# A change to a kernel

A Trainium2 kernel in raw Bass. Each change is traced through the code before it is run; then its result is given, and at the end why.

## The inputs

From the reference program:

~~~python
kernel_name = 'mk_adaln_attn_ffn_d1_seqx_r4_c42ec9'
~~~

The reference program's inputs, by name, type and shape:

~~~text
x: float32 [128, 64, 256]
cond_512: float32 [128, 128]
L0_cond_weight: float32 [256, 256]
L0_cond_bias: float32 [256]
L0_cond_affine_w: float32 [256, 128]
L0_cond_affine_b: float32 [256]
L0_attn_norm_g: float32 [256]
L0_attn_norm_b: float32 [256]
L0_attn_Wq: float32 [256, 1024]
L0_attn_Wkv: float32 [256, 2048]
L0_attn_q_scale: float32 [64]
L0_attn_k_scale: float32 [64]
L0_attn_null_kv: float32 [16, 4, 64]
L0_attn_Wout: float32 [1024, 256]
L0_cond2_k_aff_w: float32 [256, 128]
L0_cond2_k_aff_b: float32 [256]
L0_cond2_k_w: float32 [256, 256]
L0_cond2_k_b: float32 [256]
L0_cond2_o_aff_w: float32 [256, 128]
L0_cond2_o_aff_b: float32 [256]
L0_cond2_o_w: float32 [256, 256]
L0_cond2_o_b: float32 [256]
L0_ffn_signatures_raw: float32 [64, 256]
L0_ffn_knot_values: float32 [8]
L0_ffn_temperature: float32 [1]
L0_ffn_compress_w1: float32 [256, 64]
L0_ffn_compress_b1: float32 [64]
L0_ffn_compress_w2: float32 [64, 2]
L0_ffn_compress_b2: float32 [2]
L0_ffn_spline_w1: float32 [64, 2, 16]
L0_ffn_spline_b1: float32 [64, 16]
L0_ffn_spline_w2: float32 [64, 16, 1]
L0_ffn_spline_b2: float32 [64, 1]
L0_ffn_directions: float32 [64, 256]
L0_ffn_norm_gamma: float32 [256]
L0_ffn_norm_beta: float32 [256]
L0_ffn_output_scale: float32 [1]
~~~

## The kernel

This version passes the check below. Parts that the changes do not touch are left out, as marked.

~~~python
import concourse.bass as bass
from concourse import mybir
from contextlib import ExitStack
def adaln_attention_ffn(nc: bass.Bass, A: dict, out: bass.AP):
    f32, bf16 = mybir.dt.float32, mybir.dt.bfloat16
    ALU, ACT, AX = mybir.AluOpType, mybir.ActivationFunctionType, mybir.AxisListType.X
    NB, L, C = A["x"].shape
    P = 128
    BT = P // L
    T = NB * L // P
    CK = C // P
    H, DH = 16, 64
# ... lines 13 to 17 left out
    INNER = H * DH
# ... lines 19 to 21 left out
    QG = 4
    DP = 32
    NT, NC = 64, 8
    TPC = NT // NC
    KN = 8
    GRID = 16
    CH = 64
    NS = NC + NT
    GATH = 2 * GRID + GRID + GRID + 1 + C
# ... lines 31 to 33 left out
    with ctx:
        def sb(name, shape, dt=f32):
            return ctx.enter_context(nc.sbuf_tensor(name, shape, dt))
        sems = {}
        def S(name):
            if name not in sems:
                sems[name] = ctx.enter_context(nc.semaphore(name))
            return sems[name]
        def wait(eng, name, t, by=1):
            eng.wait_ge(S(name), (t + 1) * by)
        def wait_part(eng, name, t, k, of):
            eng.wait_ge(S(name), t * of + k)
        def wait_before(eng, name, t, back=1, by=1):
            if isinstance(t, int) and t < back:
                return
            eng.wait_ge(S(name), (t + 1 - back) * by)
        def wait_dma(eng, name, t, p):
            eng.wait_ge(S(name + "_even" * (not p) + "_odd" * p), (t - p) * 8 + 16)
        def wait_dma_before(eng, name, t, p):
            if isinstance(t, int) and t < 2:
                return
            eng.wait_ge(S(name + "_even" * (not p) + "_odd" * p), (t - p) * 8)
        def D(name, p):
            return S(name + "_even" * (not p) + "_odd" * p)
        ident = sb("ident", [P, P])
# ... lines 59 to 68 left out
        wsc = sb("wsc", [P, CK, NS + CH])
# ... lines 70 to 75 left out
        xin = sb("xin", [P, 2, C])
# ... lines 77 to 80 left out
        sq = sb("sq", [P, INNER])
        kn = sb("kn", [P, INNER])
        qn = sb("qn", [P, INNER])
# ... lines 84 to 88 left out
        on = sb("on", [P, INNER])
# ... lines 90 to 101 left out
        nrg = sb("nrg", [P, 2, H])
        rn = sb("rn", [P, 2, H])
        mhalf = sb("mhalf", [P, H])
        eps = sb("eps", [P, 1])
        pad = sb("pad", [P, 1])
# ... lines 107 to 110 left out
        x1 = sb("x1", [P, 2, C])
# ... lines 112 to 116 left out
        kT = sb("kT", [P, QG, P])
        E = sb("E", [P, QG, QG, P])
        ET = sb("ET", [P, QG, QG, P])
        mx2 = sb("mx2", [P, QG, QG])
# ... lines 121 to 133 stand in the diff
        pb = ctx.enter_context(nc.psum_tensor("pb", [P, 512], f32))
# ... lines 135 to 141 stand in the diff
            return dram[bass.ds(t, 1), :, :].rearrange(
                "o (g k) (h d) -> (o k h) g d", k=TG, h=H)
        def plain(dram, t):
            return dram[bass.ds(t, 1), :, :].rearrange("o p c -> (o p) c")
        def bc(ap, axis, n):
            u = ap.unsqueeze(axis)
            shape = list(u.shape)
            shape[axis] = n
            return u.broadcast_to(shape)
        def two(bank, lo):
            return bank[:, lo:lo + C].rearrange("p (k q) -> p k q", k=CK)
# ... lines 153 to 155 left out
        w2 = ET[:, :, :, :].rearrange("p a b c -> p (a b c)")[:, 0:3 * CK * C].rearrange(
# ... lines 157 to 173 left out
        dnw = oT[:, :, :].rearrange("p a b -> p (a b)")[:, 0:3 * CK * NB].rearrange(
# ... lines 175 to 181 stand in the diff
                sp.dma_start(dst, src).then_inc(S("weights"), 16)
                n[0] += 1
# ... lines 184 to 199 left out
            ld(wv[:, :, :], A["Wv"].rearrange("(k p) n -> p k n", p=P))
            ld(wout[:, :, :], A["L0_attn_Wout"].rearrange("(r p) n -> p r n", p=P))
# ... lines 202 to 442 stand in the diff
        block = ctx.enter_context(nc.Block())
        @block.sync
        def _(sp):
# ... lines 446 to 449 left out
            def step(i, p):
                if live(i, 4):
                    t = i - 4
                    wait(sp, "o2_done", t)
# ... lines 454 to 473 stand in the diff
                    sp.dma_start(plain(x1d, t), x1[:, 1 - p, :]).then_inc(D("x1_out", 1 - p), 16)
# ... lines 475 to 483 stand in the diff
            pe.wait_ge(S("weights"), 16 * LOADS)
# ... lines 485 to 516 left out
            def to_T(dst, src):
                for k in range(CK):
                    last = nc.tensor.transpose(dst[:, k, :], src[:, k * P:(k + 1) * P], ident[:, :])
                return last
# ... lines 521 to 534 left out
            yTsf = yTs[:, :, :, :].rearrange("p k b l -> p k (b l)")
# ... lines 536 to 543 stand in the diff
                    mm(pc[:, :], identb[:, :], offs, start=True, stop=False, skip_group_check=True)
                    for q in range(QG):
                        z = kT[g4 * DP:g4 * DP + DM, q, :]
                        last = mm(pc[:, q * P:(q + 1) * P], z, z, start=False, stop=(q == QG - 1),
                                  skip_group_check=True)
                    last.then_inc(S("gram"), 1)
                def e_T(g4):
# ... lines 551 to 555 left out
                    for q in range(QG):
                        last = nc.tensor.transpose(pc[:, q * P:(q + 1) * P], E[:, g4, q, :], ident[:, :])
                    last.then_inc(S("eT"), 1)
# ... lines 559 to 564 stand in the diff
                        wait_part(pe, "qT_done", i - 1, 1, 2)
                    to_T(two(pa[:, 0, :], 0), xin[:, p, :]).then_inc(S("xT"), 1)
                if o:
                    wait_part(pe, "et_done", to, QG, QG)
                    for q in range(QG):
                        for g4 in range(QG):
                            last = mm(pc[g4 * DP:(g4 + 1) * DP, q * P:(q + 1) * P],
# ... lines 572 to 577 stand in the diff
                    wait_before(pe, "x1_done", ta)
# ... lines 579 to 589 left out
                if a:
                    wait(pe, "xm_done", i)
# ... lines 592 to 598 stand in the diff
                    wait_dma(pe, "v2_in", tc, 1 - p)
# ... lines 600 to 650 left out
                if a:
                    wait(pe, "xnT_done", i)
                    for h in range(2):
                        wait_part(pe, "vbd_done", i, h + 1, 2)
# ... lines 655 to 666 stand in the diff
                if at_:
                    wait(pe, "on_done", ta)
# ... lines 669 to 692 left out
                if d:
# ... lines 694 to 700 stand in the diff
                    wait(pe, "qn_done", i)
                    four(pa[:, 0, :], qn, 0).then_inc(S("qT_mm"), 1)
                if c:
                    e_T(2)
                if a:
                    wait_part(pe, "kbd_done", i, 1, 2)
                    four(pa[:, 1, :], qn, 4).then_inc(S("qT_mm"), 1)
# ... lines 708 to 714 stand in the diff
            act.wait_ge(S("weights"), 16 * LOADS)
            act.wait_ge(S("style_mm"), 1)
            for m, col in enumerate((AB0, AB1, AB2)):
                for k in range(CK):
                    last = fn(sty[:, m, k, :], pa[:, m, k * NB:(k + 1) * NB], ACT.Identity,
                              bias=cols[:, col, k:k + 1], scale=(float(P) ** -0.5 if m == 0 else 1.0))
# ... lines 721 to 723 left out
            for m, w in enumerate((wc, wk2, wo2)):
                fn(w2[:, m, :, :], w[:, :, :], ACT.Square).then_inc(S("squares"), 1)
            act.wait_ge(S("demod_in"), 1)
            fn(drt, dsq, ACT.Sqrt).then_inc(S("demod_sqrt"), 1)
# ... lines 728 to 735 stand in the diff
                    fn(sq[:, cols_], pa[:, 2 - 2 * h, :], ACT.Square)
                    fn((kn if name == "k" else qn)[:, cols_], pa[:, 2 - 2 * h, :], ACT.Copy)\
# ... lines 738 to 751 left out
                def queries(h):
                    wait_part(act, "qT_mm", i, h + 1, 2)
                    fn(qT[:, 4 * h:4 * h + 4, :].rearrange("p r t -> p (r t)"), pa[:, h, :], ACT.Identity,
                       bias=0.0, scale=qks[:, 0:1]).then_inc(S("qT_done"), 1)
                def et(g4):
# ... lines 757 to 775 stand in the diff
                if c:
# ... lines 777 to 817 left out
                    et(0)
# ... lines 819 to 834 stand in the diff
            chain = [0]
            def link(ins):
                chain[0] += 1
                ins.then_inc(S("vector_chain"), 1)
                dve.wait_ge(S("vector_chain"), chain[0])
            for s in range(BT):
                v.memset(kbd[:, s, :, :], 0.0)
            for p in range(2):
# ... lines 843 to 848 stand in the diff
            dve.wait_ge(S("zeros"), 1)
# ... lines 850 to 854 left out
                        last = v.memset(vbd[rows, p, s, :, e, DH:V1], 1.0)
# ... lines 856 to 861 stand in the diff
            link(v.tensor_tensor(sg2, sg1, sig, ALU.subtract))
            link(v.tensor_tensor(wsc[:, :, NC:NS], sig, sg2, ALU.add))
# ... lines 864 to 894 left out
            v.tensor_scalar(qks[:, 0:1], qks[:, 0:1], 8.0, None, ALU.mult).then_inc(S("setup_dve"), 1)
            dve.wait_ge(S("setup_dve"), 1)
            def modulate(dst, src, table, t):
# ... lines 898 to 907 stand in the diff
                    v.tensor_reduce(mx2[:, g4, :], src, AX, ALU.max).then_inc(S("mix_max"), 1)
# ... lines 909 to 922 left out
                def unit(name, n, buf):
                    wait(dve, name + "_rsqrt", i)
                    z = buf[:, :].rearrange("p (h d) -> p h d", d=DH)
                    v.tensor_tensor(z, z, bc(rn[:, n, :], 2, DH), ALU.mult).then_inc(S(name + "n_done"), 1)
# ... lines 927 to 932 stand in the diff
                        .then_inc(S("av_done"), 1)
                if at_:
                    wait(dve, "sim_mm", ta)
# ... lines 936 to 979 left out
                if a:
                    wait(dve, "y_nat", i)
                    v.bn_stats(st6[:, :], pa[:, 1, 0:C]).then_inc(S("y_st6"), 1)
# ... lines 983 to 988 stand in the diff
                    wait(dve, "kxT_mm", tb)
                    modulate(kxd_, two(pb, C), dem[:, 1, :, :], tb).then_inc(S("kx_dem"), 1)
# ... lines 991 to 1014 left out
                if at_:
# ... lines 1016 to 1029 left out
                    v.tensor_tensor(on[:, 12 * DH:].rearrange("p (h d) -> p h d", d=DH), tail[:, :, 0:DH],
                                    bc(rden[:, 12:16], 2, DH), ALU.mult).then_inc(S("on_done"), 1)
                    v.tensor_tensor(pn[:, :, :], pnr[:, :, :], bc(rden[:, :], 2, NN), ALU.mult)\
# ... lines 1033 to 1038 stand in the diff
                if a:
# ... lines 1040 to 1042 left out
                if d:
                    wait(dve, "zT_mm", td)
                    modulate(zd, two(pb, C), dem[:, 2, :, :], td).then_inc(S("z_dem"), 1)
                    wait(dve, "z_dem", td)
                    v.tensor_tensor(zT[:, :, :], zd[:, :, :, :].rearrange("p k b l -> p k (b l)"),
# ... lines 1048 to 1053 stand in the diff
                    v.tensor_tensor(x1[:, 1 - p, :], ps[:, 2, 0:C], x1[:, 1 - p, :], ALU.add)\
                        .then_inc(S("x1_done"), 1)
# ... lines 1056 to 1069 stand in the diff
# ... lines 1070 to 1077 left out
# ... lines 1078 to 1094 stand in the diff
# ... lines 1095 to 1098 left out
    ar = {"x": a["x"], "condT": a["cond_512"].T}
# ... lines 1100 to 1105 left out
    ar["qk_scale"] = np.stack([np.tile(a["L0_attn_q_scale"], 2), np.tile(a["L0_attn_k_scale"], 2)], axis=1)
# ... lines 1107 to 1123 left out
    ar["alibi"] = np.concatenate([np.concatenate([z[:, :, :, :64].reshape(64, 8, 128), z[:, :, :, 64:].reshape(64, 8, 4)],
                                                 axis=2) for z in (table, table[:, :, ::-1])])
# ... lines 1126 to 1135 stand in the diff
                                 a["L0_ffn_spline_w2"].reshape(64, 16), a["L0_ffn_spline_b2"],
# ... lines 1137 to 1147 left out
~~~

## The check

Each version is built for the chip and then run in the instruction-level simulator with its race detector on. The run must end, and the outputs must be finite and agree with the reference within bounds. A version can fail by a data race, a semaphore race, a deadlock, NaN or inf, wrong values, a read of memory that it has not written, or a refusal by the build. The simulator fills memory that was never written with NaN and refuses most reads of bytes that still belong to an earlier tile. The race detector takes semaphore waits and drains, with what follows from them, as order. Queue order serves between TensorE's matmuls and transposes, except in the row-tile case below; on another engine it does not order a compute instruction's write after an earlier compute instruction's read, whatever the distance. It also counts as data races, when nothing orders them, two engines on one PSUM bank and 32-partition quadrant, reads included; two matmuls from different row tiles of one tiling mode into one bank and quadrant; and two Pool instructions in which different Q7 cores both read or both write the same 16 partitions, the cores being counted from each operand's start partition. A wait on an engine's compute instruction covers its earlier compute instructions. Most reads of SBUF or PSUM bytes last written under another tensor's name are refused, padding included.

## Change 1, to the kernel above

~~~diff
--- before.py
+++ after.py
@@ -121,13 +121,12 @@
         av = sb("av", [P, QG, P])
         rd2 = sb("rd2", [P, G])
         o2 = sb("o2", [P, G, DM])
-        on2 = sb("on2", [P, C])
+        on2 = sb("on2", [P, 2, C])
         om = sb("om", [P, CK, BT, L])
         zd = sb("zd", [P, CK, BT, L])
         zT = sb("zT", [P, CK, P])
-        zn = sb("zn", [P, C])
-        SC = sb("SC", [P, T, NS])
-        HPR = sb("HPR", [P, T, CH])
+        zn = sb("zn", [P, 2, C])
+        hT = sb("hT", [CH + 1, 2, P])
         pa = ctx.enter_context(nc.psum_tensor("pa", [P, 3, 512], f32))
         ps = ctx.enter_context(nc.psum_tensor("ps", [P, 3, 512], f32))
         pc = ctx.enter_context(nc.psum_tensor("pc", [P, 512], f32))
@@ -135,7 +134,6 @@
         x1d = nc.dram_tensor("x1d", [T, P, C], f32)
         kxdr = nc.dram_tensor("kxdr", [T, P, C], f32)
         odr = nc.dram_tensor("odr", [T, P, C], f32)
-        xfd = nc.dram_tensor("xfd", [T, P, C], f32)
         x_t = A["x"].rearrange("(t b) l c -> t (b l) c", b=BT)
         out_t = out.rearrange("(t b) l c -> t (b l) c", b=BT)
         def mixed(dram, t):
@@ -175,7 +173,7 @@
             "p (m k n) -> p m k n", m=3, k=CK)
         linear = ["L0_cond_weight", "L0_cond2_k_w", "L0_cond2_o_w"]
         affine = ["L0_cond_affine_w", "L0_cond2_k_aff_w", "L0_cond2_o_aff_w"]
-        LOADS = 30
+        LOADS = 32
         def load_all(sp):
             n = [0]
             def ld(dst, src):
@@ -202,241 +200,62 @@
             ld(wsc[:, :, NS:NS + CH], A["L0_ffn_compress_w1"].rearrange("(k p) n -> p k n", p=P))
             ld(ident[:, :], A["ident"])
             ld(coef[:, :], A["coef"])
+            ld(w2b[:, :], A["w2b"])
+            ld(b1[:, :], A["b1"])
             ld(gb[:, :, :], A["gb"])
             ld(gath[:, :], A["gath"])
             ld(offmask[:, :, :], A["offmask"])
             assert n[0] == LOADS, n[0]
-        coef = sb("coef", [P, 2 * CH + CH + 2 + KN + NC + 2])
+        coef = sb("coef", [P, 3 * KN + 2])
         gb = sb("gb", [P, 2, C])
         gath = sb("gath", [NT, GATH])
+        w2b = sb("w2b", [CH + 1, 2])
+        b1 = sb("b1", [CH, 1])
         CO = {}
         at = 0
-        for name, n in (("w2", 2 * CH), ("b1", CH), ("b2", 2), ("knots", KN), ("iota", NC), ("temp", 1),
-                        ("scale", 1)):
+        for name, n in (("knots", KN), ("behind", NC), ("steps", KN), ("temp", 1), ("scale", 1)):
             CO[name] = coef[:, at:at + n]
             at += n
         ninv = sb("ninv", [P, 2])
-        kdif = sb("kdif", [P, KN])
-        clo = sb("clo", [P, T, NC])
-        loc = sb("loc", [P, T, NC])
-        comp = sb("comp", [P, T, 2])
-        best = sb("best", [P, 2, T])
+        kk = sb("kk", [P, 2, KN - 1])
+        sc = sb("sc", [P, 2, NT])
+        cex = sb("cex", [P, 2, NC])
+        lsc = sb("lsc", [P, NC])
+        fl = sb("fl", [P, NC])
+        ge = sb("ge", [P, NC, KN - 2])
+        seg = sb("seg", [P, NC])
+        eq = sb("eq", [P, NC, KN - 1])
+        lr = sb("lr", [P, 2, NC, KN - 1])
+        lo_rise = sb("lo_rise", [P, 2, NC])
+        frac = sb("frac", [P, NC])
+        gate = sb("gate", [P, NC])
+        best = sb("best", [P, 2])
+        pick = sb("pick", [P, NC])
+        clo = sb("clo", [P, NC])
+        loc = sb("loc", [P, NC])
+        own = sb("own", [P, NC, TPC])
         oh = sb("oh", [P, 2, P])
-        ohT = sb("ohT", [NT, 2, P])
-        gs = sb("gs", [P, 2, GATH])
-        cc = sb("cc", [P, 2, 2])
-        hid = sb("hid", [P, 2, 2, GRID])
-        junk = sb("junk", [P, 2, GRID])
-        mag = sb("mag", [P, 2, 2])
-        yy = sb("yy", [P, 2, C])
-        ys6 = sb("ys6", [P, 2, 6])
-        ymv = sb("ymv", [P, 2, 2])
-        yve = sb("yve", [P, 2, 2])
-        yn = sb("yn", [P, 2, C])
+        ohT = sb("ohT", [NT, P])
+        comp = sb("comp", [P, 2, 2])
+        gs = sb("gs", [P, GATH])
+        hid = sb("hid", [P, 2, GRID])
+        junk = sb("junk", [P, GRID])
+        mag = sb("mag", [P, 2])
+        yy = sb("yy", [P, C])
+        ys6 = sb("ys6", [P, 6])
+        ymv = sb("ymv", [P, 2])
+        yve = sb("yve", [P, 2])
+        yn = sb("yn", [P, C])
+        xb = sb("xb", [P, 2, C])
         res = sb("res", [P, 2, C])
-        def tiles8(buf, part):
-            return buf[:, part * 512:(part + 1) * 512].rearrange("p (t c) -> p t c", c=NC)
-        score, knot_at, frac = tiles8(sq, 0), tiles8(sq, 1), tiles8(qn, 0)
-        low, rise, pick = tiles8(qn, 1), tiles8(on, 0), tiles8(on, 1)
-        local = tiles8(kn, 0)
-        TH = T // 2
-        prod = [z[:, :, :, :].rearrange("p a b c -> p (a b c)") for z in (E, ET)]
-        def final_loads(sp):
-            def back(t, p):
-                wait_before(sp, "res_done", t, 2)
-                wait_before(sp, "y_sum", t, 2)
-                sp.dma_start(xin[:, p, :], plain(x1d, t)).then_inc(D("x1_back", p), 16)
-                sp.dma_start(x1[:, p, :], plain(xfd, t)).then_inc(D("xf_back", p), 16)
-            def out_(t, p):
-                wait(sp, "res_done", t)
-                sp.dma_start(plain(out_t, t), res[:, p, :]).then_inc(D("out", p), 16)
-            back(0, 0)
-            back(1, 1)
-            out_(0, 0)
-            with sp.Fori(0, (T - 2) // 2) as n:
-                t = n * 2 + 2
-                back(t, 0)
-                out_(t - 1, 1)
-                back(t + 1, 1)
-                out_(t, 0)
-            out_(T - 1, 1)
-            for p in range(2):
-                sp.wait_ge(D("out", p), T * 8)
-            for name in ("kx_out", "o2_out"):
-                sp.wait_ge(S(name), T * 16)
-        def final_loop(eng, step):
-            step(0, 0)
-            step(1, 1)
-            with eng.Fori(0, (T - 2) // 2) as n:
-                t = n * 2 + 2
-                step(t, 0)
-                step(t + 1, 1)
-        def final_pe(pe):
-            def step(t, p):
-                wait(pe, "oh_done", t)
-                wait_before(pe, "ohT_done", t, 1)
-                nc.tensor.transpose(pa[:, p, 0:P], oh[:, p, :], ident[:, :]).then_inc(S("ohT_mm"), 1)
-                wait(pe, "ohT_done", t)
-                wait_before(pe, "gs_done", t, 2)
-                nc.tensor.matmul(ps[:, p, 0:GATH], ohT[:, p, :], gath[:, :], start=True, stop=True)\
-                    .then_inc(S("gathered"), 1)
-            final_loop(pe, step)
-        def final_act(act):
-            fn = nc.scalar.activation
-            act.wait_ge(S("temp_done"), 1)
-            act.wait_ge(S("scores_done"), T)
-            fn(score, SC[:, :, 0:NC], ACT.Exp, scale=ninv[:, 1:2]).then_inc(S("cluster_exp"), 1)
-            act.wait_ge(S("local_score"), 1)
-            fn(score, local, ACT.Exp, scale=ninv[:, 1:2]).then_inc(S("local_exp"), 1)
-            act.wait_ge(S("pre_bias"), 1)
-            fn(HPR[:, :, :], HPR[:, :, :], ACT.Gelu).then_inc(S("gelu_done"), 1)
-            act.wait_ge(S("comp_pre"), 1)
-            fn(comp[:, :, :], comp[:, :, :], ACT.Tanh).then_inc(S("comp_done"), 1)
-            def step(t, p):
-                wait(act, "ohT_mm", t)
-                wait_before(act, "gathered", t, 2)
-                fn(ohT[:, p, :], pa[0:NT, p, 0:P], ACT.Copy).then_inc(S("ohT_done"), 1)
-                wait(act, "gathered", t)
-                wait_before(act, "y_sum", t, 2)
-                fn(gs[:, p, :], ps[:, p, 0:GATH], ACT.Copy).then_inc(S("gs_done"), 1)
-            final_loop(act, step)
-        def final_dve(dve, link):
-            v = nc.vector
-            link(v.tensor_scalar(ninv[:, 0:1], CO["temp"], 1e-6, -1.0, ALU.add, ALU.mult))
-            v.reciprocal(ninv[:, 1:2], ninv[:, 0:1]).then_inc(S("temp_done"), 1)
-            link(v.tensor_tensor(kdif[:, 0:KN - 1], CO["knots"][:, 1:KN], CO["knots"][:, 0:KN - 1],
-                                 ALU.subtract))
-            def calibrate():
-                link(v.tensor_scalar(score, score, 1.0, None, ALU.add))
-                link(v.reciprocal(score, score))
-                link(v.tensor_scalar(score, score, float(KN - 1), None, ALU.mult))
-                link(v.tensor_scalar(knot_at, score, 1.0, None, ALU.is_ge))
-                for k in range(2, KN - 1):
-                    link(v.scalar_tensor_tensor(out=knot_at, in0=score, scalar=float(k), in1=knot_at,
-                                                op0=ALU.is_ge, op1=ALU.add))
-                link(v.tensor_tensor(frac, score, knot_at, ALU.subtract))
-                link(v.tensor_scalar(low, knot_at, 0.0, CO["knots"][:, 0:1], ALU.is_equal, ALU.mult))
-                link(v.tensor_scalar(rise, knot_at, 0.0, kdif[:, 0:1], ALU.is_equal, ALU.mult))
-                for k in range(1, KN - 1):
-                    for dst, val in ((low, CO["knots"]), (rise, kdif)):
-                        link(v.tensor_scalar(pick, knot_at, float(k), val[:, k:k + 1], ALU.is_equal, ALU.mult))
-                        link(v.tensor_tensor(dst, dst, pick, ALU.add))
-                link(v.tensor_tensor(frac, frac, rise, ALU.mult))
-                link(v.tensor_tensor(score, low, frac, ALU.add))
-            def first_best(dst):
-                link(v.tensor_reduce(best[:, 0, :], score, AX, ALU.max))
-                link(v.tensor_tensor(pick, score, bc(best[:, 0, :], 2, NC), ALU.is_equal))
-                link(v.tensor_tensor(pick, pick, bc(CO["iota"], 1, T), ALU.mult))
-                link(v.tensor_reduce(best[:, 1, :], pick, AX, ALU.min))
-                link(v.tensor_tensor(dst, bc(CO["iota"], 1, T), bc(best[:, 1, :], 2, NC), ALU.is_equal))
-            dve.wait_ge(S("cluster_exp"), 1)
-            calibrate()
-            first_best(clo[:, :, :])
-            for n in range(2):
-                t = slice(n * TH, (n + 1) * TH)
-                link(v.tensor_tensor(prod[n].rearrange("p (t c k) -> p t c k", c=NC, k=TPC),
-                                     SC[:, t, NC:NS].rearrange("p t (c k) -> p t c k", k=TPC),
-                                     bc(clo[:, t, :], 3, TPC), ALU.mult))
-                link(v.tensor_reduce(local[:, t, :], prod[n].rearrange("p (t c k) -> p t k c", c=NC, k=TPC),
-                                     AX, ALU.add))
-            v.tensor_tensor(HPR[:, :, :], HPR[:, :, :], bc(CO["b1"], 1, T), ALU.add).then_inc(S("pre_bias"), 1)
-            v.tensor_copy(local, local).then_inc(S("local_score"), 1)
-            dve.wait_ge(S("local_exp"), 1)
-            calibrate()
-            first_best(loc[:, :, :])
-            dve.wait_ge(S("gelu_done"), 1)
-            for n in range(2):
-                t = slice(n * TH, (n + 1) * TH)
-                for o in range(2):
-                    w = bc(CO["w2"][:, o * CH:(o + 1) * CH], 1, TH)
-                    buf = prod[o].rearrange("p (t n) -> p t n", n=CH)
-                    link(v.tensor_tensor(buf, HPR[:, t, :], w, ALU.mult))
-                    link(v.tensor_reduce(comp[:, t, o], buf, AX, ALU.add))
-            v.tensor_tensor(comp[:, :, :], comp[:, :, :], bc(CO["b2"], 1, T), ALU.add)\
-                .then_inc(S("comp_pre"), 1)
-            dve.wait_ge(S("comp_done"), 1)
-            def first(t, p):
-                wait_before(dve, "ohT_mm", t, 2)
-                one = lambda z: z[:, bass.ds(t, 1), :].rearrange("p o n -> p (o n)")
-                v.tensor_tensor(oh[:, p, 0:NT].rearrange("p (c k) -> p c k", k=TPC), bc(one(clo), 2, TPC),
-                                bc(one(loc), 1, NC), ALU.mult).then_inc(S("oh_done"), 1)
-                v.tensor_copy(cc[:, p, :], one(comp)).then_inc(S("cc_done"), 1)
-                wait(dve, "cc_done", t)
-                wait(dve, "gs_done", t)
-                G_ = gs[:, p, :]
-                v.scalar_tensor_tensor(out=hid[:, p, 0, :], in0=G_[:, 0:GRID], scalar=cc[:, p, 0:1],
-                                       in1=G_[:, 2 * GRID:3 * GRID], op0=ALU.mult, op1=ALU.add)\
-                    .then_inc(S("hid_0"), 1)
-                wait(dve, "hid_0", t)
-                v.scalar_tensor_tensor(out=hid[:, p, 1, :], in0=G_[:, GRID:2 * GRID], scalar=cc[:, p, 1:2],
-                                       in1=hid[:, p, 0, :], op0=ALU.mult, op1=ALU.add)\
-                    .then_inc(S("hid_1"), 1)
-                wait(dve, "hid_1", t)
-                v.scalar_tensor_tensor(out=junk[:, p, :], in0=hid[:, p, 1, :], scalar=0.0,
-                                       in1=G_[:, 3 * GRID:4 * GRID], op0=ALU.max, op1=ALU.mult,
-                                       accum_out=mag[:, p, 0:1]).then_inc(S("mag_sum"), 1)
-                wait(dve, "mag_sum", t)
-                v.tensor_scalar(mag[:, p, 1:2], mag[:, p, 0:1], G_[:, 4 * GRID:4 * GRID + 1], CO["scale"],
-                                ALU.add, ALU.mult).then_inc(S("mag_done"), 1)
-                wait(dve, "mag_done", t)
-                wait_dma(dve, "xf_back", t, p)
-                v.scalar_tensor_tensor(out=yy[:, p, :], in0=G_[:, 4 * GRID + 1:GATH], scalar=mag[:, p, 1:2],
-                                       in1=x1[:, p, :], op0=ALU.mult, op1=ALU.add).then_inc(S("y_sum"), 1)
-                wait(dve, "y_sum", t)
-                v.bn_stats(ys6[:, p, :], yy[:, p, :]).then_inc(S("y_stats"), 1)
-                wait(dve, "y_stats", t)
-                v.memset(pad[:, :], 0.0)
-                v.bn_aggr(ymv[:, p, :], ys6[:, p, :]).then_inc(S("y_moments"), 1)
-            def second(t, p):
-                wait(dve, "y_rsqrt", t)
-                wait_before(dve, "res_done", t, 2)
-                v.tensor_scalar(yn[:, p, :], yy[:, p, :], ymv[:, p, 0:1], yve[:, p, 1:2],
-                                ALU.subtract, ALU.mult).then_inc(S("yn_done"), 1)
-            first(0, 0)
-            first(1, 1)
-            second(0, 0)
-            with dve.Fori(0, (T - 2) // 2) as n:
-                t = n * 2 + 2
-                first(t, 0)
-                second(t - 1, 1)
-                first(t + 1, 1)
-                second(t, 0)
-            second(T - 1, 1)
-        def final_pool(pool):
-            g = nc.gpsimd
-            def rsqrt(t, p):
-                wait(pool, "y_moments", t)
-                g.tensor_tensor(yve[:, p, 0:1], ymv[:, p, 1:2], eps[:, :], ALU.add).then_inc(S("yve_0"), 1)
-                wait(pool, "yve_0", t)
-                g.tensor_tensor(yve[:, p, 1:2], yve[:, p, 0:1], mhalf[:, 0:1], ALU.pow)\
-                    .then_inc(S("y_rsqrt"), 1)
-            def scale(t, p):
-                wait_dma(pool, "x1_back", t, p)
-                wait_dma_before(pool, "out", t, p)
-                g.tensor_tensor(xin[:, p, :], xin[:, p, :], gb[:, 1, :], ALU.add).then_inc(S("x1_beta"), 1)
-                wait(pool, "yn_done", t)
-                g.tensor_tensor(yn[:, p, :], yn[:, p, :], gb[:, 0, :], ALU.mult).then_inc(S("yn_gamma"), 1)
-                wait(pool, "yn_gamma", t)
-                wait(pool, "x1_beta", t)
-                g.tensor_tensor(res[:, p, :], yn[:, p, :], xin[:, p, :], ALU.add).then_inc(S("res_done"), 1)
-            rsqrt(0, 0)
-            rsqrt(1, 1)
-            scale(0, 0)
-            with pool.Fori(0, (T - 2) // 2) as n:
-                t = n * 2 + 2
-                rsqrt(t, 0)
-                scale(t - 1, 1)
-                rsqrt(t + 1, 1)
-                scale(t, 0)
-            scale(T - 1, 1)
         def pipeline(eng, step):
-            first, last = 6, T - 2
+            first, last = 10, T - 2
             for i in range(first):
                 step(i, i % 2)
             with eng.Fori(0, (last - first) // 2) as n:
                 step(n * 2 + first, 0)
                 step(n * 2 + first + 1, 1)
-            for i in range(last, T + 5):
+            for i in range(last, T + 8):
                 step(i, i % 2)
         def live(i, behind):
             return not isinstance(i, int) or 0 <= i - behind < T
@@ -454,20 +273,22 @@
                     sp.dma_start(mixed(odr, t), o2[:, :, :]).then_inc(S("o2_out"), 16)
                 if live(i, -1):
                     x_load(i + 1, 1 - p)
+                if live(i, 8):
+                    wait(sp, "res_done", i - 8)
+                    sp.dma_start(plain(out_t, i - 8), res[:, p, :]).then_inc(D("out", p), 16)
+                if live(i, 6):
+                    wait_dma(sp, "x1_out", i - 6, p)
+                    sp.dma_start(xb[:, p, :], plain(x1d, i - 6)).then_inc(D("x1_back", p), 16)
+                if live(i, 4):
+                    t = i - 4
+                    wait(sp, "o2_out", t, 16)
+                    sp.dma_start(on2[:, p, :], plain(odr, t)).then_inc(D("on2_in", p), 16)
                 if live(i, 2):
                     t = i - 2
                     wait(sp, "kxn_done", t)
                     sp.dma_start(plain(kxdr, t), kxn[:, :]).then_inc(S("kx_out"), 16)
                     wait(sp, "kx_out", t, 16)
                     sp.dma_start(v2[:, p, :, 0:DM], mixed(kxdr, t)).then_inc(D("v2_in", p), 16)
-                if live(i, 5):
-                    t = i - 5
-                    wait(sp, "zn_done", t)
-                    sp.dma_start(plain(xfd, t), zn[:, :]).then_inc(S("xf_out"), 16)
-                if live(i, 4):
-                    t = i - 4
-                    wait(sp, "o2_out", t, 16)
-                    sp.dma_start(on2[:, :], plain(odr, t)).then_inc(S("on2_in"), 16)
                 if live(i, 1):
                     t = i - 1
                     wait(sp, "x1_done", t)
@@ -475,9 +296,7 @@
             x_load(0, 0)
             pipeline(sp, step)
             for p in range(2):
-                sp.wait_ge(D("x1_out", p), T * 8)
-            sp.wait_ge(S("xf_out"), T * 16)
-            final_loads(sp)
+                sp.wait_ge(D("out", p), T * 8)
         @block.tensor
         def _(pe):
             mm = nc.tensor.matmul
@@ -536,8 +355,8 @@
             wv4 = wv[:, :, :].rearrange("p k (r e d) -> p k r e d", r=HP, e=2)
             offs = offmask[:, :, :].rearrange("p a b -> p (a b)")
             def step(i, p):
-                ta, tb, tc, to, td = i - 1, i - 2, i - 3, i - 4, i - 5
-                a, at_, b, c, o, d = (live(i, n) for n in range(6))
+                ta, tb, tc, to, td, te, tf = (i - n for n in range(1, 8))
+                a, at_, b, c, o, d, e, f = (live(i, n) for n in range(8))
                 def gram(g4):
                     if g4:
                         wait_part(pe, "e_done", tc, g4, QG)
@@ -559,6 +378,16 @@
                 def out_half(r0):
                     for r in range(r0, r0 + 4):
                         mm(ps[:, 2, 0:C], oT[:, r, :], wout[:, r, :], start=(r == 0), stop=False)
+                if f:
+                    wait(pe, "oh_done", tf)
+                    if e:
+                        wait(pe, "hidden", te)
+                        wait(pe, "scores_done", te)
+                    if p == 1:
+                        wait(pe, "gelu_done", te)
+                        for u in range(2):
+                            mm(pb[:, C + 2 * u:C + 2 * u + 2], hT[:, u, :], w2b[:, :], start=True, stop=True)
+                    nc.tensor.transpose(pb[:, 0:P], oh[:, 1 - p, :], ident[:, :]).then_inc(S("ohT_mm"), 1)
                 if a:
                     wait_dma(pe, "x_in", i, p)
                     if not (isinstance(i, int) and i == 0):
@@ -572,6 +401,10 @@
                                       v2[:, p, q * QG + g4, :], ET[:, g4, q, :], start=True, stop=True,
                                       skip_group_check=True)
                     last.then_inc(S("av_mm"), 1)
+                if f:
+                    wait(pe, "ohT_done", tf)
+                    mm(pb[:, 0:GATH], ohT[:, :], gath[:, :], start=True, stop=True)\
+                        .then_inc(S("gathered"), 1)
                 if at_:
                     wait(pe, "kbd_done", ta, 2)
                     wait(pe, "qT_done", ta, 2)
@@ -592,7 +425,11 @@
                     wait_before(pe, "qT_done", i, 1, 2)
                     linear_T(two(pa[:, 1, :], 0), wc, xm).then_inc(S("yT_mm"), 1)
                 if b:
-                    wait_before(pe, "scores_done", tb, 4)
+                    if f:
+                        wait(pe, "gs_done", tf)
+                    elif e:
+                        wait(pe, "hidden", te)
+                        wait(pe, "scores_done", te)
                     wait(pe, "x1_done", tb)
                     to_T(two(pb, 0), x1[:, p, :]).then_inc(S("x1T"), 1)
                 if c:
@@ -655,12 +492,12 @@
                         project(pa[:, 2 - 2 * h, :], lambda k: xnT[:, k, :],
                                 lambda k: wq[:, k, h * 512:(h + 1) * 512]).then_inc(S("q_mm"), 1)
                 if d:
-                    wait(pe, "on2_in", td, 16)
+                    wait_dma(pe, "on2_in", td, 1 - p)
                     if b:
                         wait(pe, "kxn_done", tb)
-                    else:
-                        wait_before(pe, "scores_done", td)
-                    to_T(two(pb, 0), on2).then_inc(S("omT"), 1)
+                    elif f:
+                        wait(pe, "gs_done", tf)
+                    to_T(two(pb, 0), on2[:, 1 - p, :]).then_inc(S("omT"), 1)
                 if a:
                     wait(pe, "kn_done", i)
                     four(pa[:, 1, :], kn, 0).then_inc(S("kT_mm"), 1)
@@ -694,7 +531,10 @@
                     wait(pe, "zT_done", td)
                     from_T(two(pb, 0), zT).then_inc(S("zn_mm"), 1)
                     for k in range(CK):
-                        last = mm(pb[:, C:C + NS + CH], zT[:, k, :], wsc[:, k, :],
+                        mm(pb[:, C:C + NS], zT[:, k, :], wsc[:, k, 0:NS],
+                           start=(k == 0), stop=(k == CK - 1), skip_group_check=True)
+                    for k in range(CK):
+                        last = mm(pb[0:CH, C + P:C + 2 * P], wsc[:, k, NS:NS + CH], zT[:, k, :],
                                   start=(k == 0), stop=(k == CK - 1), skip_group_check=True)
                     last.then_inc(S("score_mm"), 1)
                 if a:
@@ -708,7 +548,6 @@
                 if c:
                     e_T(3)
             pipeline(pe, step)
-            final_pe(pe)
         @block.scalar
         def _(act):
             fn = nc.scalar.activation
@@ -728,8 +567,8 @@
             act.wait_ge(S("nullw_mm"), 1)
             fn(nullw[:, :], pb[0:H * NN, C:2 * C], ACT.Copy).then_inc(S("setup_act"), 1)
             def step(i, p):
-                ta, tb, tc, td = i - 1, i - 2, i - 3, i - 5
-                a, at_, b, c, o, d = (live(i, n) for n in range(6))
+                ta, tb, tc, td, te, tf = (i - n for n in (1, 2, 3, 5, 6, 7))
+                a, at_, b, c, o, d, e, f = (live(i, n) for n in range(8))
                 def raw(name, h):
                     wait_part(act, name + "_mm", i, h + 1, 2)
                     cols_ = slice(h * 512, (h + 1) * 512)
@@ -757,19 +596,32 @@
                     wait_part(act, "eT", tc, g4 + 1, QG)
                     fn(ET[:, g4, :, :].rearrange("p b c -> p (b c)"), pc[:, :], ACT.Copy)\
                         .then_inc(S("et_done"), 1)
+                if f:
+                    wait(act, "ohT_mm", tf)
+                    if p == 1:
+                        if e:
+                            wait_before(act, "y_sum", tf)
+                        fn(comp[:, :, :], pb[:, C:C + 4].rearrange("p (u o) -> p u o", u=2), ACT.Tanh)
+                    fn(ohT[:, :], pb[0:NT, 0:P], ACT.Copy).then_inc(S("ohT_done"), 1)
+                    wait(act, "gathered", tf)
+                    wait_before(act, "y_sum", tf)
+                    fn(gs[:, :], pb[:, 0:GATH], ACT.Copy).then_inc(S("gs_done"), 1)
+                if c:
+                    wait(act, "mix_kT", tc)
+                    fn(kT[:, :, :].rearrange("p a b -> p (a b)"), pc[:, :], ACT.Copy)\
+                        .then_inc(S("kT_done"), 1)
                 if a:
                     wait_before(act, "x1T", i, 2)
                     wait_dma_before(act, "x1_out", i, p)
                     wait(act, "xT", i)
                     fn(x1[:, p, :], xin[:, p, :], ACT.Copy).then_inc(S("x_copied"), 1)
-                if c:
-                    wait(act, "mix_kT", tc)
-                    fn(kT[:, :, :].rearrange("p a b -> p (a b)"), pc[:, :], ACT.Copy)\
-                        .then_inc(S("kT_done"), 1)
                 if a:
                     wait_before(act, "q_norm", i)
                     raw("k", 0)
                     raw("k", 1)
+                if e:
+                    wait(act, "local_score", te)
+                    fn(lsc[:, :], lsc[:, :], ACT.Exp, scale=ninv[:, 1:2]).then_inc(S("local_exp"), 1)
                 if at_:
                     wait(act, "pr_sub", ta)
                     fn(pr[:, :, :], pr[:, :, :], ACT.Exp).then_inc(S("probs"), 1)
@@ -819,16 +671,22 @@
                 if d:
                     wait(act, "zn_mm", td)
                     wait(act, "score_mm", td)
-                    wait_before(act, "xf_out", td, 1, 16)
-                    fn(zn[:, :], pb[:, 0:C], ACT.Copy).then_inc(S("zn_done"), 1)
+                    wait_before(act, "y_sum", td, 2)
+                    fn(zn[:, 1 - p, :], pb[:, 0:C], ACT.Copy).then_inc(S("zn_done"), 1)
+                    fn(cex[:, 1 - p, :], pb[:, C:C + NC], ACT.Exp, scale=ninv[:, 1:2])\
+                        .then_inc(S("cluster_exp"), 1)
+                    fn(hT[0:CH, 1 - p, :], pb[0:CH, C + P:C + 2 * P], ACT.Identity, bias=b1[:, :])\
+                        .then_inc(S("hidden"), 1)
                 if a:
                     queries(0)
                 if c:
                     et(2)
                 if a:
                     queries(1)
+                if d and p == 0:
+                    wait(act, "hidden", td)
+                    fn(hT[0:CH, :, :], hT[0:CH, :, :], ACT.Gelu).then_inc(S("gelu_done"), 2)
             pipeline(act, step)
-            final_act(act)
         @block.vector
         def _(dve):
             v = nc.vector
@@ -843,6 +701,7 @@
                 v.memset(vbd[:, p, :, :, :, :], 0.0)
             v.memset(nvbd, 0.0)
             v.memset(oh[:, :, :], 0.0)
+            v.memset(hT[CH:CH + 1, :, :], 1.0)
             v.memset(mhalf[:, :], -0.5)
             v.memset(eps[:, :], LN_EPS)
             v.memset(v2[:, :, :, :], 0.0).then_inc(S("zeros"), 1)
@@ -856,6 +715,10 @@
             last.then_inc(S("ones"), 1)
             dve.wait_ge(S("weights"), 16 * LOADS)
             v.tensor_copy(identb[:, :], ident[:, :])
+            v.tensor_copy(kk[:, 0, :], CO["knots"][:, 0:KN - 1])
+            v.tensor_tensor(kk[:, 1, :], CO["knots"][:, 1:KN], CO["knots"][:, 0:KN - 1], ALU.subtract)
+            link(v.tensor_scalar(ninv[:, 0:1], CO["temp"], 1e-6, -1.0, ALU.add, ALU.mult))
+            v.reciprocal(ninv[:, 1:2], ninv[:, 0:1])
             v.tensor_scalar(sg1, sig, 0.3, None, ALU.is_gt)
             link(v.tensor_scalar(sg2, sig, -0.3, None, ALU.is_lt))
             link(v.tensor_tensor(sg1, sg1, sg2, ALU.subtract))
@@ -898,10 +761,87 @@
                 return v.tensor_tensor(
                     dst[:, :, :, :], src.rearrange("p k (b l) -> p k b l", b=BT),
                     bc(table[:, :, bass.ds(t * BT, BT)], 3, L), ALU.mult)
+            LINKS = 2 * (10 + 4) + 1
             by_pair = lambda z: z[:, :].rearrange("p (r e) -> p r e", e=2)
             def step(i, p):
-                ta, tb, tc, to, td = i - 1, i - 2, i - 3, i - 4, i - 5
-                a, at_, b, c, o, d = (live(i, n) for n in range(6))
+                ta, tb, tc, to, td, te, tf = (i - n for n in range(1, 8))
+                a, at_, b, c, o, d, e, f = (live(i, n) for n in range(8))
+                links = [0]
+                def route(ins):
+                    links[0] += 1
+                    ins.then_inc(S("routing_chain"), 1)
+                    wait_part(dve, "routing_chain", te, links[0], LINKS)
+                def calibrate(e_):
+                    route(v.tensor_scalar(fl[:, :], e_, 1.0, None, ALU.add))
+                    route(v.reciprocal(fl[:, :], fl[:, :]))
+                    route(v.tensor_scalar(fl[:, :], fl[:, :], float(KN - 1), None, ALU.mult))
+                    route(v.tensor_tensor(ge[:, :, :], bc(fl[:, :], 2, KN - 2),
+                                          bc(CO["steps"][:, 1:KN - 1], 1, NC), ALU.is_ge))
+                    route(v.tensor_reduce(seg[:, :], ge[:, :, :], AX, ALU.add))
+                    v.tensor_tensor(frac[:, :], fl[:, :], seg[:, :], ALU.subtract)
+                    route(v.tensor_tensor(eq[:, :, :], bc(seg[:, :], 2, KN - 1),
+                                          bc(CO["steps"][:, 0:KN - 1], 1, NC), ALU.is_equal))
+                    for n in range(2):
+                        ins = v.tensor_tensor(lr[:, n, :, :], eq[:, :, :], bc(kk[:, n, :], 1, NC), ALU.mult)
+                    route(ins)
+                    route(v.tensor_reduce(lo_rise[:, :, :], lr[:, :, :, :], AX, ALU.add))
+                    route(v.tensor_tensor(frac[:, :], frac[:, :], lo_rise[:, 1, :], ALU.mult))
+                    route(v.tensor_tensor(gate[:, :], lo_rise[:, 0, :], frac[:, :], ALU.add))
+                def first_best(dst):
+                    route(v.tensor_reduce(best[:, 0:1], gate[:, :], AX, ALU.max))
+                    route(v.scalar_tensor_tensor(out=pick[:, :], in0=gate[:, :], scalar=best[:, 0:1],
+                                                 in1=CO["behind"], op0=ALU.is_equal, op1=ALU.mult))
+                    route(v.tensor_reduce(best[:, 1:2], pick[:, :], AX, ALU.min))
+                    route(v.tensor_scalar(dst, CO["behind"], best[:, 1:2], None, ALU.is_equal))
+                def choose_cluster():
+                    wait(dve, "cluster_exp", te)
+                    calibrate(cex[:, p, :])
+                    first_best(clo[:, :])
+                    wait(dve, "scores_done", te)
+                    route(v.tensor_tensor(own[:, :, :], sc[:, p, :].rearrange("p (c k) -> p c k", k=TPC),
+                                          bc(clo[:, :], 2, TPC), ALU.mult))
+                    v.tensor_reduce(lsc[:, :], own[:, :, :].rearrange("p c k -> p k c"), AX, ALU.add)\
+                        .then_inc(S("local_score"), 1)
+                def choose_tile():
+                    wait(dve, "local_exp", te)
+                    calibrate(lsc[:, :])
+                    first_best(loc[:, :])
+                    assert links[0] == LINKS
+                    wait_before(dve, "ohT_mm", te, 2)
+                    v.tensor_tensor(oh[:, p, 0:NT].rearrange("p (c k) -> p c k", k=TPC),
+                                    bc(clo[:, :], 2, TPC), bc(loc[:, :], 1, NC), ALU.mult)\
+                        .then_inc(S("oh_done"), 1)
+                def spline():
+                    wait(dve, "gs_done", tf)
+                    v.scalar_tensor_tensor(out=hid[:, 0, :], in0=gs[:, 0:GRID], scalar=comp[:, 1 - p, 0:1],
+                                           in1=gs[:, 2 * GRID:3 * GRID], op0=ALU.mult, op1=ALU.add)\
+                        .then_inc(S("hid_0"), 1)
+                    wait(dve, "hid_0", tf)
+                    v.scalar_tensor_tensor(out=hid[:, 1, :], in0=gs[:, GRID:2 * GRID],
+                                           scalar=comp[:, 1 - p, 1:2], in1=hid[:, 0, :],
+                                           op0=ALU.mult, op1=ALU.add).then_inc(S("hid_1"), 1)
+                    wait(dve, "hid_1", tf)
+                    v.scalar_tensor_tensor(out=junk[:, :], in0=hid[:, 1, :], scalar=0.0,
+                                           in1=gs[:, 3 * GRID:4 * GRID], op0=ALU.max, op1=ALU.mult,
+                                           accum_out=mag[:, 0:1]).then_inc(S("mag_sum"), 1)
+                    wait(dve, "mag_sum", tf)
+                    v.tensor_scalar(mag[:, 1:2], mag[:, 0:1], gs[:, 4 * GRID:4 * GRID + 1], CO["scale"],
+                                    ALU.add, ALU.mult).then_inc(S("mag_done"), 1)
+                    wait(dve, "mag_done", tf)
+                    v.scalar_tensor_tensor(out=yy[:, :], in0=gs[:, 4 * GRID + 1:GATH], scalar=mag[:, 1:2],
+                                           in1=zn[:, 1 - p, :], op0=ALU.mult, op1=ALU.add)\
+                        .then_inc(S("y_sum"), 1)
+                def moments():
+                    wait(dve, "y_sum", tf)
+                    v.bn_stats(ys6[:, :], yy[:, :]).then_inc(S("y_stats"), 1)
+                    wait(dve, "y_stats", tf)
+                    v.memset(pad[:, :], 0.0)
+                    v.bn_aggr(ymv[:, :], ys6[:, :]).then_inc(S("y_moments"), 1)
+                def normalise():
+                    wait(dve, "y_rsqrt", tf)
+                    wait_before(dve, "res_done", tf)
+                    v.tensor_scalar(yn[:, :], yy[:, :], ymv[:, 0:1], yve[:, 1:2],
+                                    ALU.subtract, ALU.mult).then_inc(S("yn_done"), 1)
                 def soften(g4):
                     wait_part(dve, "gram", tc, g4 + 1, QG)
                     src = pc[:, :].rearrange("p (q n) -> p q n", n=P)
@@ -927,6 +867,8 @@
                 if a:
                     wait(dve, "xT", i)
                     modulate(xm, two(pa[:, 0, :], 0), sty[:, 0, :, :], i).then_inc(S("xm_done"), 1)
+                if e:
+                    choose_cluster()
                 if o:
                     wait(dve, "av_mm", to)
                     v.tensor_copy(av[:, :, :].rearrange("p a b -> p (a b)"), pc[:, :])\
@@ -983,6 +925,8 @@
                     wait(dve, "y_st6", i)
                     v.memset(pad[:, :], 0.0)
                     v.bn_aggr(mv[:, :], st6[:, :]).then_inc(S("y_mv"), 1)
+                if e:
+                    choose_tile()
                 if c:
                     soften(0)
                 if b:
@@ -1033,6 +977,9 @@
                         .then_inc(S("pn_done"), 1)
                 if c:
                     soften(2)
+                if f:
+                    spline()
+                    moments()
                 if d:
                     wait(dve, "omT", td)
                     modulate(om, two(pb, 0), sty[:, 2, :, :], td).then_inc(S("om_done"), 1)
@@ -1048,6 +995,8 @@
                                     bc(cols[:, OB, :], 2, P), ALU.add).then_inc(S("zT_done"), 1)
                 if a:
                     unit("q", 0, qn)
+                if f:
+                    normalise()
                 if at_:
                     wait(dve, "out_mm", ta)
                     wait(dve, "x_copied", ta)
@@ -1056,14 +1005,11 @@
                 if c:
                     et(1)
                 if d:
-                    wait(dve, "zn_done", td)
-                    v.tensor_copy(SC[:, bass.ds(td, 1), :].rearrange("p o n -> p (o n)"), pb[:, C:C + NS])
-                    v.tensor_copy(HPR[:, bass.ds(td, 1), :].rearrange("p o n -> p (o n)"),
-                                  pb[:, C + NS:C + NS + CH]).then_inc(S("scores_done"), 1)
+                    wait(dve, "hidden", td)
+                    v.tensor_copy(sc[:, 1 - p, :], pb[:, C + NC:C + NS]).then_inc(S("scores_done"), 1)
                 if c:
                     et(3)
             pipeline(dve, step)
-            final_dve(dve, link)
         @block.gpsimd
         def _(pool):
             g = nc.gpsimd
@@ -1078,17 +1024,37 @@
             g.memset(ve[:, :], 0.0).then_inc(S("setup_pool"), 1)
             pool.wait_ge(S("setup_pool"), 1)
             def step(i, p):
+                tf = i - 7
+                def powers(name, n):
+                    wait(pool, name + "_guard", i)
+                    g.tensor_tensor(rn[:, n, :], nrg[:, n, :], mhalf[:, :], ALU.pow)\
+                        .then_inc(S(name + "_rsqrt"), 1)
                 if live(i, 0):
                     wait(pool, "y_mv", i)
                     g.tensor_tensor(ve[:, :], mv[:, 1:2], eps[:, :], ALU.add).then_inc(S("y_var"), 1)
                     wait(pool, "y_var", i)
                     g.tensor_tensor(rs[:, :], ve[:, :], mhalf[:, 0:1], ALU.pow).then_inc(S("y_rstd"), 1)
-                    for n, name in ((1, "k"), (0, "q")):
-                        wait(pool, name + "_guard", i)
-                        g.tensor_tensor(rn[:, n, :], nrg[:, n, :], mhalf[:, :], ALU.pow)\
-                            .then_inc(S(name + "_rsqrt"), 1)
+                    powers("k", 1)
+                if live(i, 7):
+                    wait_dma(pool, "x1_back", tf, 1 - p)
+                    g.tensor_tensor(xb[:, 1 - p, :], xb[:, 1 - p, :], gb[:, 1, :], ALU.add)\
+                        .then_inc(S("x1_beta"), 1)
+                    wait(pool, "y_moments", tf)
+                    g.tensor_tensor(yve[:, 0:1], ymv[:, 1:2], eps[:, :], ALU.add).then_inc(S("yve_0"), 1)
+                    wait(pool, "yve_0", tf)
+                    g.tensor_tensor(yve[:, 1:2], yve[:, 0:1], mhalf[:, 0:1], ALU.pow)\
+                        .then_inc(S("y_rsqrt"), 1)
+                if live(i, 0):
+                    powers("q", 0)
+                if live(i, 7):
+                    wait(pool, "yn_done", tf)
+                    g.tensor_tensor(yn[:, :], yn[:, :], gb[:, 0, :], ALU.mult).then_inc(S("yn_gamma"), 1)
+                    wait(pool, "yn_gamma", tf)
+                    wait(pool, "x1_beta", tf)
+                    wait_dma_before(pool, "out", tf, 1 - p)
+                    g.tensor_tensor(res[:, 1 - p, :], yn[:, :], xb[:, 1 - p, :], ALU.add)\
+                        .then_inc(S("res_done"), 1)
             pipeline(pool, step)
-            final_pool(pool)
 _OUT = ((128, 64, 256), "float32")
 def kernel(**inputs):
     import numpy as np
@@ -1126,10 +1092,11 @@
     import ml_dtypes
     own = np.arange(128)[:, None] // 16 == np.arange(128)[None, :] // 16
     ar["offmask"] = np.repeat(np.where(own, 0.0, -1e30).astype(ml_dtypes.bfloat16)[:, None, :], 4, axis=1)
-    row_of = np.concatenate([a["L0_ffn_compress_w2"].T.reshape(-1), a["L0_ffn_compress_b1"],
-                             a["L0_ffn_compress_b2"], a["L0_ffn_knot_values"],
-                             np.arange(8, dtype=np.float32) - 8, a["L0_ffn_temperature"],
+    row_of = np.concatenate([a["L0_ffn_knot_values"], np.arange(8, dtype=np.float32) - 8,
+                             np.arange(8, dtype=np.float32), a["L0_ffn_temperature"],
                              a["L0_ffn_output_scale"]])
+    ar["w2b"] = np.concatenate([a["L0_ffn_compress_w2"], a["L0_ffn_compress_b2"][None, :]])
+    ar["b1"] = a["L0_ffn_compress_b1"].reshape(64, 1)
     ar["coef"] = np.repeat(row_of[None, :], 128, axis=0)
     ar["gb"] = np.repeat(np.stack([a["L0_ffn_norm_gamma"], a["L0_ffn_norm_beta"]])[None], 128, axis=0)
     ar["gath"] = np.concatenate([a["L0_ffn_spline_w1"].reshape(64, 32), a["L0_ffn_spline_b1"],
~~~

### Trace

1. Hunks, in order.
 - Buffers: `on2`, `zn`, `xb` become two-slot; `hT` [65,2,128] is new; `SC`, `HPR`, `xfd` go.
 - Loads: LOADS 30 to 32 (`w2b`, `b1`); `coef` is re-laid; small routing buffers are added.
 - The whole `final_*` phase goes. `pipeline` has first=10 and runs to T+8.
 - SP: new `out`, `x1_back` and two-slot `on2_in` DMAs.
 - PE: block `f` (`w2b` matmuls, `ohT_mm`, `gathered`) in bank `pb`, new waits before `b` and `d`, split score matmul.
 - ACT: `comp`, `ohT`, `gs`, `lsc`, `cex`, `hT`; `kT` moves ahead of the `x1` copy.
 - DVE: setup of `kk`/`ninv`, `choose_cluster`, `choose_tile`, `spline`, `moments`, `normalise`, `sc`.
 - Pool: `xb`, `yve`, `res`. Host: `row_of`, `w2b`, `b1`.

2. Counts. T = 128*64/128 = 64. `coef` is 8+8+8+1+1 = 26 = 3*KN+2, matching `row_of`. Two new `ld` calls match 32. The loop covers steps 10 to 61 with even starts, then 62 to 71; at 71 `live(i, 8)` gives tile 63, the last output. Chain: `calibrate` has 10 `route` calls and `first_best` 4; twice 14 plus one for `own` is 29 = LINKS, so `te*29+k` follows on from tile to tile.

3. Does the parity of `hT` and `comp` agree? At step 5 (p=1) tile 0 goes to slot 0. At step 6 tile 1 goes to slot 1 and the Gelu over both slots adds 2. At step 7 PE waits `gelu_done` for te=1, value 2, and makes both outputs; spline tile 0 reads `comp[:, 0]`, and step 8 tile 1 reads `comp[:, 1]`. Last: step 68 gives tile 63 and the Gelu, value 64; step 69 waits for 64; step 70 uses slot 1. No slot gets Gelu twice, because each is rewritten between. Row 64 is set to 1.0 before `zeros`, at a legal start partition.

4. Are `hT` and `comp` overwritten too soon? ACT writes `hT` slot 0 at step 7 after `wait(act, "ohT_mm", tf)`, and that transpose is issued after both `w2b` matmuls; PE matmuls complete in program order. `comp` is overwritten after `wait_before(act, "y_sum", tf)`, behind both readers.

5. Bank `pb` inside `f`. `comp` uses columns 256..259, `ohT` 0..127, `gathered` 0..320 (GATH = 321), so `gathered` covers the comp columns. ACT reads comp, then `ohT` with the increment; PE waits `ohT_done` before `gathered`, and that covers both reads. The next `pb` writer, `b`, waits `gs_done`; without `b` (66 to 68), `d` waits it.

6. Step 69 to 70: `e` is dead at 70, so does the transpose race with the `gs` read of tile 62? PE waits `oh_done` for 63. That DVE instruction follows `wait(dve, "local_exp", te)`, and ACT issues `local_exp` of 63 after `gs` of 62 in step 69. The path is closed. At step 6, `elif e` supplies `hidden` and `scores_done` of tile 0, equal to the former count; for steps 2 to 5 the removed wait was skipped as well (tb below 4).

7. Step `d` in `pb`: `zT_done` follows the read of columns 256..511, then the scores go to 256..327 and the hidden layer to partitions 0..63, columns 384..511. The Trainium skill's PSUM page says a starting matmul clears the written bits of the bank in its quadrants. Here the score group ends before the hidden group starts, so neither loses a partial sum. ACT reads, then DVE copies `sc` after `hidden`; PE's next `f` waits on both. No two engines meet in the bank.

8. Slots of `zn`, `cex`, `sc`. ACT writes `zn[:, 1 - p]` for i-5; the earlier tile i-7 is read in `spline`, and `wait_before(act, "y_sum", td, 2)` requires exactly that tile. Its `gs_done` is earlier on ACT, so this is no cycle. `cex` and `sc` of tile i-7 were consumed in step i-1.

9. DVE chain. `frac` carries no increment, but the following routed instructions are waited, which covers it; the same holds for the first `lr`. `clo` is rewritten after twelve or more routes of the next tile, covering the `oh` reader. `lsc` passes to ACT through `local_score` and back through `local_exp`. Could `yy` be rewritten while `normalise` of the previous tile reads it? At step 70 no route runs, but `hid_0` through `mag_done` waits lie between. `ymv` and `yve` are handed over by `y_moments` and `y_rsqrt`.

10. Values. `behind` is -8..-1, so the minimum of the product picks the first maximum, and equality gives a one-hot. `steps[1:7]` counts the segment 0..6; `kk` holds low knots and rises. `own` reduced over c gives 8 values per row. Shapes agree.

11. SP and Pool. `xb[:, p]` for i-6 is loaded after `res_done` of i-8, the slot's last reader, and after `x1_out` of i-6. `res[:, 1 - p]` is written after `out` of tf-2. Is `on2[:, p]` for i-4 overwritten early? `o2_out` follows `o2_done`, which needs `av_mm` of step i, after PE's `omT` of step i-1; that PE step had passed the `on2_in` wait, so no two loads share a semaphore count in flight.

12. Deadlock. Pool now waits `y_moments` before `powers("q", 0)`; DVE issues `moments` before `unit("q")`. ACT's `local_exp` stands after both `raw("k")`, while DVE waits for it before `soften(0)`. Does `k_mm` need a later DVE result? Its lines are left out. The first printed wait on `xnT_done` stands at the q projection, after v, so k seems independent of it; the printed lines show no cycle. `kT` ahead of the `x1` copy delays only `x_copied`, consumed a step later.

13. Legality. `then_inc(S("gelu_done"), 2)` is the one unusual count. The Trainium skill asks compute semaphores to increment by 1, but nothing printed shows a refusal; the waits take the sum te+1. GpSimd touches only SBUF. Space shrinks by about 34 KiB from `SC` and `HPR` alone.

14. Forecast: no fault followed through. The riskiest new access is the shared `pb` bank, closed by `wait(pe, "gs_done", tf)` and `wait(pe, "scores_done", te)`. What remains is the unseen place of `k_mm` and the increment of 2. The version is expected to pass.

Verdict before the run: it passes the check (chance of passing: 77 in 100).

### Result

The version passed the check.

## Why change 1 passed

A near version deadlocked:

~~~text
DeadlockException: Deadlock detected!
simulate(): machine quiescent with 19 timeline(s) still parked — deadlock:
  core 0 I-145: parked on SemWait { wait: SyncWait { sync_type: semaphore, id: 111, ant_name: Some("o2_done"), wait_mode: sem_ge_imm, wait_value: Some(4), wait_reg: None }, receive_overhead_ns: 0 }
  core 0 I-1595: parked on SemWait { wait: SyncWait { sync_type: semaphore, id: 186, ant_name: Some("ohT_done"), wait_mode: sem_ge_imm, wait_value: Some(1), wait_reg: None }, receive_overhead_ns: 29 }
[cut]
~~~

From that version to this one:

~~~diff
--- before.py
+++ after.py
@@ -597,9 +597,4 @@
                     fn(ET[:, g4, :, :].rearrange("p b c -> p (b c)"), pc[:, :], ACT.Copy)\
                         .then_inc(S("et_done"), 1)
-                if a:
-                    wait_before(act, "x1T", i, 2)
-                    wait_dma_before(act, "x1_out", i, p)
-                    wait(act, "xT", i)
-                    fn(x1[:, p, :], xin[:, p, :], ACT.Copy).then_inc(S("x_copied"), 1)
                 if f:
                     wait(act, "ohT_mm", tf)
@@ -616,4 +611,9 @@
                     fn(kT[:, :, :].rearrange("p a b -> p (a b)"), pc[:, :], ACT.Copy)\
                         .then_inc(S("kT_done"), 1)
+                if a:
+                    wait_before(act, "x1T", i, 2)
+                    wait_dma_before(act, "x1_out", i, p)
+                    wait(act, "xT", i)
+                    fn(x1[:, p, :], xin[:, p, :], ACT.Copy).then_inc(S("x_copied"), 1)
                 if a:
                     wait_before(act, "q_norm", i)
~~~

The deciding place is the order of two ACT blocks in `step`.

The copy into `x1[:, p, :]` first runs `wait_before(act, "x1T", i, 2)`. At i=7 that asks for a count of 6, that is, tile 5. PE makes tile 5's `x1T` in its own step 7, in block `b`. That is after `wait(pe, "ohT_done", tf)` and, in both versions, `wait(pe, "gs_done", tf)`. After step 6 the count is only 5.

ACT must therefore run the `f` block (`ohT`, then `gs`) before the copy. This version does: `.then_inc(S("ohT_done"), 1)` and `.then_inc(S("gs_done"), 1)` precede `wait_before(act, "x1T", i, 2)`.

The near version put the copy first. ACT then waits for `x1T`, and PE waits for `ohT_done`, which ACT has not reached. The message shows I-1595 on `ohT_done` at 1, which is tile 0, step 7, the first step with `f` live; it is likely the PE wait. I-145 on `o2_done` at 4 is likely SP's wait for tile 3 in the same step. ACT's parked wait is likely in the cut part.

The rule comes from the code: each engine meets its waits in program order. The earlier kernel had no `f` block in this loop, so the copy could stand first.

The trace in hindsight. The forecast was right, but the trace missed the deadlock that the order avoids. Step 12 came nearest: of the blocks that now precede the `x1` copy it looked only at `kT`, and it did not test the copy's `x1T` wait against PE's `ohT_done` wait in the same step.

Step 1 has one slip that decides nothing: `xb` does not become two-slot, the diff adds it as a new buffer. The counts hold: 29 links, GATH 321, steps 10 to 61 then 62 to 71, `gelu_done` 64, and 34 KiB freed (18432 + 16384 bytes).

Step 12 rested on left-out lines for `k_mm`; the run shows that no deadlock arises there. Step 13's doubt about the increment of 2 is settled for the build and the simulator; its effect on a chip is not run.

To carry over. When a new handshake between two engines is put into a software-pipelined step, list each engine's waits in program order for the first step where it is live. An older wait that the partner meets only later in that same step, such as `x1T` here, must stand behind the new signal.
